# A change to a kernel

A Trainium2 kernel in Tile for eight cores. Each change is traced through the code before it is run; then its result is given, and at the end why.

## The inputs

From the reference program:

~~~python
kernel_name = 'mk_hybrid_d1_jaxref_r8_5093e1'
~~~

The reference program's inputs, by name, type and shape, before any split over the cores:

~~~text
L0_attn_a_x: bfloat16 [8, 256, 128]
L0_attn_a_Win: bfloat16 [128, 512]
L0_attn_a_bin: bfloat16 [512]
L0_attn_a_Wx: bfloat16 [256, 40]
L0_attn_a_bx: bfloat16 [40]
L0_attn_a_Wdt: bfloat16 [8, 256]
L0_attn_a_bdt: bfloat16 [256]
L0_attn_a_A_log: bfloat16 [256, 16]
L0_attn_a_Dp: bfloat16 [256]
L0_attn_a_Wout: bfloat16 [256, 128]
L0_attn_a_bout: bfloat16 [128]
L0_attn_b_ternary_factor_u: bfloat16 [1024, 128]
L0_attn_b_ternary_factor_v: bfloat16 [1024, 128]
L0_ffn_Wp1: bfloat16 [128, 128]
L0_ffn_bp1: bfloat16 [128]
L0_ffn_Wp2: bfloat16 [128, 8]
L0_ffn_bp2: bfloat16 [8]
L0_ffn_W1: bfloat16 [8, 128, 256]
L0_ffn_b1: bfloat16 [8, 256]
L0_ffn_W2: bfloat16 [8, 256, 128]
L0_ffn_b2: bfloat16 [8, 128]
L0_ffn_Wo: bfloat16 [128, 128]
L0_ffn_bo: bfloat16 [128]
~~~

## The kernel

This version passes the check below.

~~~python
import concourse.bass as bass
import concourse.tile as tile
from concourse import mybir
AF = mybir.ActivationFunctionType
ALU = mybir.AluOpType
ET = mybir.EngineType
BF = mybir.dt.bfloat16
HF = mybir.dt.float16
F32 = mybir.dt.float32
U32 = mybir.dt.uint32
FL = "p a b -> p (a b)"
def input_shard_spec():
    return {"L0_attn_a_x": (("core_a", "core_b", "hbm"), None, None)}
def kernel(tc, ins, outs):
    nc = tc.nc
    W = {k.replace("L0_attn_a_", "a_").replace("L0_attn_b_", "b_").replace("L0_ffn_", "f_"): v for k, v in ins.items()}
    with (
        tc.sbuf_pool(name="const", bufs=1) as cp,
        tc.sbuf_pool(name="work", bufs=1) as wp,
        tc.psum_pool(name="psum", bufs=1) as pp,
        tc.tile_pool(name="dram", bufs=1, space=bass.MemoryType.DRAM) as dp,
    ):
        with tc.manual_schedule(engines={ET.PE, ET.Activation, ET.DVE, ET.Pool, ET.SP}):
            _body(tc, nc, W, outs[0], cp, wp, pp, dp)
def _body(tc, nc, W, out, cp, wp, pp, dp):
    V, S, G, T = nc.vector, nc.scalar, nc.gpsimd, nc.tensor
    def ct(shape, dt, name):
        return cp.tile(shape, dt, name=name)
    def wt(shape, dt, name, bufs=1):
        return wp.tile(shape, dt, name=name, tag=name, bufs=bufs)
    def bank(name, dt=F32, n=512):
        return pp.tile([128, n], dt, name=name, tag="w", bufs=3)
    def acc(name):
        return pp.tile([128, 512], F32, name=name, tag="acc", bufs=1)
    def big(name, dt=F32, n=1024):
        return pp.tile([128, n], dt, name=name, tag="F", bufs=2)
    def load(name, shape, src):
        t = ct(shape, BF, name)
        nc.sync.dma_start(out=t[:], in_=src)
        return t
    x0 = load("x0", [128, 2, 128], W["a_x"][0].rearrange("(p b) d -> p b d", b=2))
    win = load("win", [128, 512], W["a_Win"][:, :])
    binr = load("binr", [1, 512], W["a_bin"][None, :])
    wx = load("wx", [128, 2, 40], W["a_Wx"].rearrange("(k p) n -> p k n", p=128))
    bxr = load("bxr", [1, 40], W["a_bx"][None, :])
    wds = ct([65, 256], BF, "wds")
    V.memset(wds[:], 0.0)
    nc.sync.dma_start(out=wds[0:8, :], in_=W["a_Wdt"][:, :])
    nc.sync.dma_start(out=wds[32:40, :], in_=W["a_Wdt"][:, :])
    nc.sync.dma_start(out=wds[64:65, :], in_=W["a_bdt"][None, :])
    alog = load("alog", [128, 2, 16], W["a_A_log"].rearrange("(k p) n -> p k n", p=128))
    with nc.allow_non_contiguous_dma(reason="small column load"):
        dpar = load("dpar", [128, 2], W["a_Dp"].rearrange("(k p) -> p k", p=128))
    un = load("un", [128, 8, 128], W["b_ternary_factor_u"].rearrange("(k p) d -> p k d", p=128))
    vn = load("vn", [128, 8, 128], W["b_ternary_factor_v"].rearrange("(k p) d -> p k d", p=128))
    wout = load("wout", [128, 2, 128], W["a_Wout"].rearrange("(k p) n -> p k n", p=128))
    boutr = load("boutr", [1, 2, 128], W["a_bout"][None, None, :].broadcast_to([1, 2, 128]))
    idf = ct([128, 128], F32, "idf")
    G.memset(idf[:], 0.0)
    G.affine_select(out=idf[:], in_=idf[:], compare_op=ALU.not_equal, fill=1.0, base=0, pattern=[[-1, 128]], channel_multiplier=1)
    S.preload_act_table_set("exp_and_others")
    ones = ct([1, 256], BF, "ones")
    V.memset(ones[:], 1.0)
    ones32 = ct([1, 256], F32, "ones32")
    V.memset(ones32[:], 1.0)
    onec = ct([128, 1], HF, "onec")
    V.memset(onec[:], 1.0)
    mhalf = ct([128, 2], F32, "mhalf")
    V.memset(mhalf[:], -0.5)
    zrow = ct([1, 256], BF, "zrow")
    V.memset(zrow[:], 0.0)
    lomat = ct([128, 2, 128], BF, "lomat")
    V.memset(lomat[:], 0.0)
    idh = ct([128, 128], HF, "idh")
    V.tensor_copy(out=idh[:], in_=idf[:])
    idb = ct([128, 128], BF, "idb")
    V.tensor_copy(out=idb[:], in_=idf[:])
    dps = wt([65, 256], HF, "dps")
    V.memset(dps[:], 0.0)
    V.memset(dps[64:65, :], 1.0)
    da = wt([128, 2, 16, 256], F32, "da")
    def warm(n):
        ps = bank("warm")
        for _ in range(n):
            T.matmul(ps[:, :128], lhsT=idb[:], rhs=idb[:], start=True, stop=True)
    warm(20)
    G.memset(da[:, :, :, 0:1], 0.0)
    def layernorm(xt, xn):
        st = wt([128, 2, 6], F32, "st")
        mv = wt([128, 2, 2], F32, "mv")
        rs = wt([128, 2], F32, "rs")
        for b in (1, 0):
            V.bn_stats(out=st[:, b, :], in_=xt[:, b, :])
        for b in (1, 0):
            V.bn_aggr(out=mv[:, b, :], in_=st[:, b, :])
        V.tensor_scalar(out=rs[:], in0=mv[:, :, 1], scalar1=1e-5, scalar2=None, op0=ALU.add)
        G.tensor_tensor(out=rs[:], in0=rs[:], in1=mhalf[:], op=ALU.pow)
        for b in (1, 0):
            V.tensor_scalar(out=xn[:, b, :], in0=xt[:, b, :], scalar1=mv[:, b, 0:1], scalar2=rs[:, b : b + 1], op0=ALU.subtract, op1=ALU.mult)
    xn = wt([128, 2, 128], F32, "xn1")
    layernorm(x0, xn)
    wxh = ct([128, 2, 40], BF, "wxh")
    G.tensor_scalar(out=wxh[:], in0=wx[:], scalar1=0.5, scalar2=1.0, op0=ALU.mult, op1=ALU.mult)
    wxf = ct([128, 2, 16], F32, "wxf")
    G.tensor_scalar(out=wxf[:], in0=wx[:, :, 24:40], scalar1=0.5, scalar2=1.0, op0=ALU.mult, op1=ALU.mult)
    bxf = ct([1, 16], F32, "bxf")
    G.tensor_copy(out=bxf[:], in_=bxr[:, 24:40])
    dph = ct([128, 2], F32, "dph")
    G.tensor_scalar(out=dph[:], in0=dpar[:], scalar1=0.5, scalar2=1.0, op0=ALU.mult, op1=ALU.mult)
    xnT = wt([128, 256], HF, "xn1T")
    xnTv = xnT[:].rearrange("d (p b) -> d b p", b=2)
    xnlo = wt([128, 1], HF, "xn1lo")
    xs_ps = [bank("xs_ps"), bank("xs_ps")]
    for k in range(2):
        T.matmul(xs_ps[k][:, :256], lhsT=binr[:, k * 128 : k * 128 + 128], rhs=ones[:], start=True, stop=False)
    pts = {}
    for b in (1, 0):
        pts[b] = big("pt")
        T.transpose(out=pts[b][:, :128], in_=xn[:, b, :], identity=idf[:])
    V.tensor_copy(out=xnTv[:, 1, :], in_=pts[1][:, :128])
    S.copy(out=xnTv[:, 0, :], in_=pts[0][:, :128])
    V.tensor_tensor(out=xnlo[:], in0=pts[1][:, 127:128], in1=xnT[:, 255:256], op=ALU.subtract)
    th = wt([128, 2, 256], F32, "th")
    xs2 = wt([128, 2, 256], HF, "xs2")
    xsl = wt([128, 2], F32, "xsl")
    xslo = wt([128, 2], HF, "xslo")
    for k in range(2):
        T.matmul(xs_ps[k][:, :256], lhsT=win[:, k * 128 : k * 128 + 128], rhs=xnT[:], start=False, stop=False)
        T.matmul(xs_ps[k][:, 255:256], lhsT=win[:, k * 128 : k * 128 + 128], rhs=xnlo[:], start=False, stop=True)
    warm(2)
    xp_ps = bank("xp_ps")
    T.matmul(xp_ps[:40, :256], lhsT=bxr[:], rhs=ones[:], start=True, stop=False)
    z_ps = big("z_ps")
    def mm_z(k):
        c = 256 + k * 128
        T.matmul(z_ps[:, k * 512 : k * 512 + 256], lhsT=binr[:, c : c + 128], rhs=ones[:], start=True, stop=False)
        T.matmul(z_ps[:, k * 512 : k * 512 + 256], lhsT=win[:, c : c + 128], rhs=xnT[:], start=False, stop=False)
        T.matmul(z_ps[:, k * 512 + 255 : k * 512 + 256], lhsT=win[:, c : c + 128], rhs=xnlo[:], start=False, stop=True)
    mm_z(0)
    zv = z_ps[:].rearrange("p (k c) -> p k c", k=2)[:, :, :256]
    z2 = wt([128, 2, 256], F32, "z2")
    zt = wt([128, 2, 256], F32, "zt")
    for k in range(2):
        S.activation(out=th[:, k, :], in_=xs_ps[k][:, :256], func=AF.Tanh, scale=0.5)
    aexp = ct([128, 2, 16], F32, "aexp")
    S.activation(out=aexp[:], in_=alog[:], func=AF.Exp)
    S.activation(out=zt[:, 0, :], in_=zv[:, 0, :], func=AF.Tanh, scale=0.5)
    for k in range(2):
        V.scalar_tensor_tensor(out=xs2[:, k, :], in0=th[:, k, :], scalar=1.0, in1=xs_ps[k][:, :256], op0=ALU.add, op1=ALU.mult)
        V.scalar_tensor_tensor(out=xsl[:, k : k + 1], in0=th[:, k, 255:256], scalar=1.0, in1=xs_ps[k][:, 255:256], op0=ALU.add, op1=ALU.mult)
    V.tensor_tensor(out=xslo[:], in0=xsl[:], in1=xs2[:, :, 255], op=ALU.subtract)
    for k in range(2):
        T.matmul(xp_ps[:40, :256], lhsT=wxh[:, k, :], rhs=xs2[:, k, :], start=False, stop=False)
    for k in range(2):
        T.matmul(xp_ps[:40, 255:256], lhsT=wxh[:, k, :], rhs=xslo[:, k : k + 1], start=False, stop=(k == 1))
    mm_z(1)
    bp = big("bp")
    T.matmul(bp[:, 0:32], lhsT=ones[:, :128], rhs=bxr[:, None, 8:24].broadcast_to([1, 2, 16]), start=True, stop=False)
    for b in range(2):
        for k in range(2):
            T.matmul(bp[:, b * 16 : b * 16 + 16], lhsT=xs2[:, k, b * 128 : (b + 1) * 128], rhs=wxh[:, k, 8:24], start=False, stop=(b == 1 and k == 1))
    V.tensor_copy(out=dps[0:8, :], in_=xp_ps[:8, :256])
    V.tensor_tensor(out=dps[32:40, :], in0=xp_ps[:8, :256], in1=dps[0:8, :], op=ALU.subtract)
    bt = wt([128, 32], F32, "bt")
    V.tensor_copy(out=bt[:], in_=bp[:, 0:32])
    xpT = wt([40, 256], HF, "xpT")
    S.copy(out=xpT[:], in_=xp_ps[:40, :256])
    S.activation(out=zt[:, 1, :], in_=zv[:, 1, :], func=AF.Tanh, scale=0.5)
    S.preload_act_table_set("natural_log_exp_and_others")
    cdr = dp.tile([16, 256], HF, name="cdr")
    nc.sync.dma_start(out=cdr[:], in_=xpT[24:40, :])
    cbc = wt([128, 16, 256], HF, "cbc")
    nc.sync.dma_start(out=cbc[:], in_=cdr[:][None, :, :].broadcast_to([128, 16, 256]))
    wp1 = load("wp1", [128, 128], W["f_Wp1"][:, :])
    wp2 = load("wp2", [128, 8], W["f_Wp2"][:, :])
    bp1r = load("bp1r", [1, 128], W["f_bp1"][None, :])
    bp2r = load("bp2r", [1, 8], W["f_bp2"][None, :])
    w1 = load("w1", [128, 8, 256], W["f_W1"].rearrange("e h f -> h e f"))
    b1r = load("b1r", [1, 8, 256], W["f_b1"][None, :, :])
    w2 = load("w2", [128, 8, 2, 128], W["f_W2"].rearrange("e (k p) h -> p e k h", p=128))
    b2r = load("b2r", [1, 8, 128], W["f_b2"][None, :, :])
    wo = load("wo", [128, 128], W["f_Wo"][:, :])
    bor = load("bor", [1, 2, 128], W["f_bo"][None, None, :].broadcast_to([1, 2, 128]))
    delta = wt([128, 2, 256], F32, "delta")
    dx = wt([128, 2, 256], HF, "dx")
    dta = wt([128, 2, 256], F32, "dta")
    dxT = wt([128, 2, 256], HF, "dxT")
    warm(3)
    dt_ps = [bank("dt_ps"), bank("dt_ps")]
    for k in range(2):
        T.matmul(dt_ps[k][:, :256], lhsT=wds[:, k * 128 : (k + 1) * 128], rhs=dps[:], start=True, stop=True)
    T.matmul(bp[:, 512:528], lhsT=ones32[:, :128], rhs=bxf[:], start=True, stop=False)
    for k in range(2):
        T.matmul(bp[:, 512:528], lhsT=xsl[:, k : k + 1].broadcast_to([128, 128]), rhs=wxf[:, k, :], start=False, stop=(k == 1))
    clast = wt([128, 16], F32, "clast")
    aneg = ct([128, 2, 16], F32, "aneg")
    V.tensor_scalar(out=aneg[:], in0=aexp[:], scalar1=-1.0, scalar2=None, op0=ALU.mult)
    V.scalar_tensor_tensor(out=z2[:], in0=zt[:], scalar=1.0, in1=zv, op0=ALU.add, op1=ALU.mult)
    V.tensor_copy(out=clast[:], in_=bp[:, 512:528])
    dg = wt([128, 2, 16, 128], HF, "dg")
    def diag(n0, nn):
        for b in range(2):
            G.affine_select(
                out=dg[:, b, n0 : n0 + nn, :],
                in_=bt[:, b * 16 + n0 : b * 16 + n0 + nn, None].broadcast_to([128, nn, 128]),
                compare_op=ALU.is_equal, fill=0.0, base=0, pattern=[[0, nn], [-1, 128]], channel_multiplier=1,
            )
    diag(0, 2)
    diag(2, 2)
    dpd = ct([128, 2, 128], BF, "dpd")
    for k in range(2):
        G.affine_select(out=dpd[:, k, :], in_=dph[:, k : k + 1].broadcast_to([128, 128]), compare_op=ALU.is_equal, fill=0.0, base=0, pattern=[[-1, 128]], channel_multiplier=1)
    for g in range(1, 4):
        diag(g * 4, 4)
    def sp_act(k):
        S.activation(out=dta[:, k, :], in_=dt_ps[k][:, :256], func=AF.Abs)
        S.activation(out=dta[:, k, :], in_=dta[:, k, :], func=AF.Exp, scale=-1.0)
        S.activation(out=dta[:, k, :], in_=dta[:, k, :], func=AF.Ln, bias=1.0)
    def sp_dx(k):
        V.scalar_tensor_tensor(out=delta[:, k, :], in0=dt_ps[k][:, :256], scalar=0.0, in1=dta[:, k, :], op0=ALU.max, op1=ALU.add)
        V.scalar_tensor_tensor(out=dx[:, k, :], in0=xs2[:, k, :], scalar=0.5, in1=delta[:, k, :], op0=ALU.mult, op1=ALU.mult)
    def sp_dxT(k):
        pt = bank("ptx", HF, 1024)
        for b in range(2):
            T.transpose(out=pt[:, b * 128 : (b + 1) * 128], in_=dx[:, k, b * 128 : (b + 1) * 128], identity=idh[:])
        V.tensor_copy(out=dxT[:, :, k * 128 : (k + 1) * 128], in_=pt[:, 0:256].rearrange("p (a b) -> p a b", a=2))
    hs = wt([128, 2, 16, 256], F32, "hs")
    hc = wt([128, 2, 16, 256], BF, "hc")
    ysum = wt([128, 2], F32, "ysum")
    ysc = wt([128, 16], F32, "ysc")
    groups = [(0, 0, 2, 2), (0, 2, 2, 2), (0, 4, 4, 4), (0, 8, 4, 4), (0, 12, 4, 4), (1, 0, 4, 4), (1, 4, 4, 4), (1, 8, 4, 3), (1, 12, 3, 2), (1, 15, 1, 0)]
    Fs = {}
    def g_exp(i):
        k, g0, gn, _ = groups[i]
        for n in range(g0, g0 + gn):
            S.activation(out=da[:, k, n, 1:], in_=delta[:, k, 1:], func=AF.Exp, scale=aneg[:, k, n : n + 1])
    def g_dbx(i):
        k, g0, gn, _ = groups[i]
        Fs[i] = big("dbx")
        for j in range(gn):
            for b in range(2):
                T.matmul(Fs[i][:, j * 256 + b * 128 : j * 256 + b * 128 + 128], lhsT=dxT[:, b, k * 128 : (k + 1) * 128], rhs=dg[:, b, g0 + j, :], start=True, stop=True)
    def g_scan(i):
        k, g0, gn, _ = groups[i]
        gs = slice(g0, g0 + gn)
        V.tensor_tensor_scan(out=hs[:, k, gs, :].rearrange(FL), data0=da[:, k, gs, :].rearrange(FL), data1=Fs[i][:, : gn * 256], initial=0.0, op0=ALU.mult, op1=ALU.add)
    def g_hc(i):
        k, g0, gn, pn = groups[i]
        if pn:
            G.tensor_tensor(out=hc[:, k, g0 : g0 + pn, :], in0=hs[:, k, g0 : g0 + pn, :], in1=cbc[:, g0 : g0 + pn, :], op=ALU.mult)
        if pn < gn:
            V.tensor_tensor(out=hc[:, k, g0 + pn : g0 + gn, :], in0=hs[:, k, g0 + pn : g0 + gn, :], in1=cbc[:, g0 + pn : g0 + gn, :], op=ALU.mult)
    def g_sum(i):
        k, g0, gn, pn = groups[i]
        ns = list(range(g0 + pn, g0 + gn)) + list(range(g0, g0 + pn))
        for n in ns:
            T.matmul(y_ps[k][:, :256], lhsT=idb[:], rhs=hc[:, k, n, :], start=False, stop=(i in (4, len(groups) - 1) and n == ns[-1]))
    sp_act(0)
    sp_dx(0)
    g_exp(0)
    warm(6)
    sp_dxT(0)
    g_dbx(0)
    g_exp(1)
    g_dbx(1)
    y_ps = [acc("y_ps"), None]
    def y_init(k):
        if y_ps[k] is None:
            y_ps[k] = bank("y_ps")
        T.matmul(y_ps[k][:, :256], lhsT=dpd[:, k, :], rhs=xs2[:, k, :], start=True, stop=False)
    y_init(0)
    g_scan(0)
    g_exp(2)
    uT = ct([128, 1024], BF, "uT")
    vT = ct([128, 1024], BF, "vT")
    def uvt(src, dst):
        ps = bank("uvt", BF, 1024)
        for k in range(8):
            T.transpose(out=ps[:, k * 128 : (k + 1) * 128], in_=src[:, k, :], identity=idb[:])
        S.mul(out=dst[:], in_=ps[:], mul=1.0 / 32)
    wouth = ct([128, 2, 128], BF, "wouth")
    yz = wt([128, 2, 2, 128], BF, "yz")
    yl = wt([128, 2], F32, "yl")
    wp1f = ct([128, 128], F32, "wp1f")
    wp2f = ct([128, 8], F32, "wp2f")
    bp1f = ct([1, 128], F32, "bp1f")
    bp2f = ct([1, 8], F32, "bp2f")
    bos = ct([1, 2, 128], BF, "bos")
    pb = "d (p b) -> d b p"
    def last_sum(k):
        V.tensor_tensor_reduce(out=ysc[:], in0=hs[:, k, :, 255], in1=clast[:], scale=1.0, scalar=0.0, op0=ALU.mult, op1=ALU.add, accum_out=ysum[:, k : k + 1])
        V.scalar_tensor_tensor(out=yl[:, k : k + 1], in0=xsl[:, k : k + 1], scalar=dph[:, k : k + 1], in1=ysum[:, k : k + 1], op0=ALU.mult, op1=ALU.add)
    def y_out(k):
        last_sum(k)
        V.tensor_tensor(out=yz[:, k, :, :], in0=z2[:, k, :].rearrange(pb, b=2), in1=y_ps[k][:, :256].rearrange(pb, b=2), op=ALU.mult)
        V.scalar_tensor_tensor(out=lomat[:, k, 127:128], in0=yl[:, k : k + 1], scalar=z2[:, k, 255:256], in1=yz[:, k, 1, 127:128], op0=ALU.mult, op1=ALU.subtract)
    o_ps = None
    def o_mm(k):
        for b in range(2):
            T.matmul(o_ps[:, b * 128 : (b + 1) * 128], lhsT=yz[:, k, b, :], rhs=wouth[:, k, :], start=False, stop=False)
        T.matmul(o_ps[:, 128:256], lhsT=lomat[:, k, :], rhs=wouth[:, k, :], start=False, stop=(k == 1))
    n = len(groups)
    for i in range(1, n):
        if i + 1 < n:
            g_dbx(i + 1)
        if i == 1:
            sp_act(1)
        if i + 2 < n:
            g_exp(i + 2)
        g_scan(i)
        if i == 2:
            sp_dx(1)
        if i == 3:
            sp_dxT(1)
            y_init(1)
        g_hc(i - 1)
        if i >= 3:
            g_sum(i - 3)
        if i == 4:
            uvt(un, uT)
            G.tensor_scalar(out=wouth[:], in0=wout[:], scalar1=0.5, scalar2=1.0, op0=ALU.mult, op1=ALU.mult)
        if i == 5:
            uvt(vn, vT)
        if i == 7:
            S.preload_act_table_set("gelu_and_others")
            S.copy(out=wp1f[:], in_=wp1[:])
            S.copy(out=wp2f[:], in_=wp2[:])
            S.copy(out=bp1f[:], in_=bp1r[:])
            S.copy(out=bp2f[:], in_=bp2r[:])
            S.mul(out=bos[:], in_=bor[:], mul=1.0 / 64)
        if i == 8:
            y_out(0)
            o_ps = bank("o_ps")
            T.matmul(o_ps[:, :256], lhsT=ones[:, :128], rhs=boutr[:].rearrange(FL), start=True, stop=False)
            o_mm(0)
    g_hc(n - 1)
    for i in (n - 3, n - 2, n - 1):
        g_sum(i)
    y_out(1)
    o_mm(1)
    x1 = wt([128, 2, 128], F32, "x1")
    V.tensor_tensor(out=x1[:].rearrange(FL), in0=x0[:].rearrange(FL), in1=o_ps[:, :256], op=ALU.add)
    def ffn(xt, xo):
        xn = wt([128, 2, 128], F32, "xnf")
        layernorm(xt, xn)
        base = wt([128, 2, 128], F32, "base")
        G.tensor_tensor(out=base[:], in0=xt[:], in1=xn[:], op=ALU.add)
        xl = wt([128, 1], F32, "xl")
        warm(14)
        xnT = wt([128, 256], HF, "xnfT")
        pts = {}
        for b in (1, 0):
            pts[b] = big("ptf")
            T.transpose(out=pts[b][:, :128], in_=xn[:, b, :], identity=idf[:])
        V.tensor_copy(out=xl[:], in_=pts[1][:, 127:128])
        V.tensor_copy(out=xnT[:, 128:256], in_=pts[1][:, :128])
        S.copy(out=xnT[:, 0:128], in_=pts[0][:, :128])
        rp = bank("rp")
        T.matmul(rp[:, 0:1], lhsT=bp1f[:], rhs=ones32[:, 0:1], start=True, stop=False)
        T.matmul(rp[:, 0:1], lhsT=wp1f[:], rhs=xl[:], start=False, stop=True)
        h1 = wt([128, 1], F32, "h1")
        S.activation(out=h1[:], in_=rp[:, 0:1], func=AF.Gelu)
        lp = bank("lp")
        T.matmul(lp[:1, 0:8], lhsT=ones32[:, 0:1], rhs=bp2f[:], start=True, stop=False)
        T.matmul(lp[:1, 0:8], lhsT=h1[:], rhs=wp2f[:], start=False, stop=True)
        mx = wt([1, 8], F32, "mx")
        ix = wt([1, 8], U32, "ix")
        V.max(out=mx[:], in_=lp[:1, 0:8])
        V.max_index(out=ix[:], in_max=mx[:], in_values=lp[:1, 0:8])
        op = acc("op")
        T.matmul(op[:, :256], lhsT=ones[:, :128], rhs=bos[:].rearrange(FL), start=True, stop=False)
        warm(5)
        e = T.value_load(ix[0:1, 0:1], min_val=0, max_val=7)
        w1v = w1[:].rearrange("p e f -> p (e f)")
        b1v = b1r[:].rearrange("p e f -> p (e f)")
        w2v = w2[:].rearrange("p e k h -> p (e k h)")
        b2v = b2r[:].rearrange("p e f -> p (e f)")
        hps = [bank("hp"), bank("hp")]
        hT = wt([128, 2, 256], HF, "hT")
        for k in range(2):
            T.matmul(hps[k][:, :256], lhsT=w1v[:, bass.ds(e * 256 + k * 128, 128)], rhs=xnT[:], start=True, stop=False)
            T.matmul(hps[k][:, :256], lhsT=b1v[:, bass.ds(e * 256 + k * 128, 128)], rhs=ones[:], start=False, stop=True)
            S.activation(out=hT[:, k, :], in_=hps[k][:, :256], func=AF.Gelu)
        warm(3)
        rr = big("rr")
        T.matmul(rr[:, :256], lhsT=b2v[:, bass.ds(e * 128, 128)], rhs=ones[:], start=True, stop=False)
        for k in range(2):
            T.matmul(rr[:, :256], lhsT=w2v[:, bass.ds(e * 256 + k * 128, 128)], rhs=hT[:, k, :], start=False, stop=(k == 1))
        rT = wt([128, 256], HF, "rT")
        V.tensor_scalar(out=rT[:], in0=rr[:, :256], scalar1=1.0 / 64, scalar2=None, op0=ALU.mult)
        warm(4)
        for b in range(2):
            T.matmul(op[:, b * 128 : (b + 1) * 128], lhsT=rT[:, b * 128 : (b + 1) * 128], rhs=wo[:], start=False, stop=(b == 1))
        V.scalar_tensor_tensor(out=xo[:].rearrange(FL), in0=op[:, :256], scalar=0.3 * 64, in1=base[:].rearrange(FL), op0=ALU.mult, op1=ALU.add)
    x2 = wt([128, 2, 128], F32, "x2")
    ffn(x1, x2)
    xn = wt([128, 2, 128], HF, "xn3")
    layernorm(x2, xn)
    qT = wt([128, 256], HF, "qT")
    warm(18)
    pts = {}
    for b in (1, 0):
        pts[b] = big("pt3", HF, 2048)
        T.transpose(out=pts[b][:, :128], in_=xn[:, b, :], identity=idh[:])
    V.tensor_copy(out=qT[:, 128:256], in_=pts[1][:, :128])
    S.copy(out=qT[:, 0:128], in_=pts[0][:, :128])
    quv = wt([128, 8, 2, 256], HF, "quv")
    uvn = wt([128, 8, 2, 2, 128], HF, "uvn")
    q1 = wt([128, 8, 2, 256], HF, "q1")
    sums = wt([128, 2, 8], F32, "sums")
    gp = acc("gp")
    tqs = {}
    def p_quv(k):
        ks = slice(k * 128, (k + 1) * 128)
        ps = bank("quv_ps")
        T.matmul(ps[:, 0:256], lhsT=uT[:, ks], rhs=qT[:], start=True, stop=True)
        T.matmul(ps[:, 256:512], lhsT=vT[:, ks], rhs=qT[:], start=True, stop=True)
        V.tensor_copy(out=quv[:, k, :, :].rearrange(FL), in_=ps[:])
    def p_uvn(k, eng):
        ps = bank("uvn_ps")
        ks = slice(k * 128, (k + 1) * 128)
        for b in range(2):
            for j, w in enumerate((uT, vT)):
                c = j * 256 + b * 128
                T.matmul(ps[:, c : c + 128], lhsT=qT[:, b * 128 : (b + 1) * 128], rhs=w[:, ks], start=True, stop=True)
        eng(out=uvn[:, k, :, :, :].rearrange("p a b c -> p (a b c)"), in_=ps[:])
    def p_F(k, j):
        Fp = big("Fp")
        for b in range(2):
            for hh in range(2):
                pr = slice(hh * 64, hh * 64 + 64)
                c = hh * 512 + b * 256
                T.matmul(Fp[:, c : c + 256], lhsT=quv[pr, k, j, b * 128 : b * 128 + 128], rhs=quv[pr, k, 1 - j, :], start=True, stop=True)
        tq = wt([128, 2, 2, 256], HF, f"tq{j}", bufs=3)
        S.activation(out=tq[:].rearrange("p a b c -> p (a b c)"), in_=Fp[:], func=AF.Tanh, scale=0.5)
        tqs[k, j] = tq
    def p_qp(k, j):
        ps = bank("qp")
        for b in range(2):
            for hh in range(2):
                T.matmul(ps[hh * 64 : hh * 64 + 64, 0:256], lhsT=uvn[:, k, j, b, hh * 64 : hh * 64 + 64], rhs=tqs[k, j][:, hh, b, :], start=(b == 0), stop=(b == 1))
        V.tensor_scalar(out=q1[:, k, j, :], in0=ps[:, :256], scalar1=sums[:, j, k : k + 1], scalar2=None, op0=ALU.add)
    def p_gp(k):
        for j, w in ((1, un), (0, vn)):
            for b in range(2):
                bs = slice(b * 128, b * 128 + 128)
                T.matmul(gp[:, bs], lhsT=q1[:, k, j, bs], rhs=w[:, k, :], start=False, stop=(k == 7 and j == 0 and b == 1))
    ps_u, ps_v = bank("quv_u"), bank("quv_v")
    T.matmul(ps_u[:, 0:256], lhsT=uT[:, 0:128], rhs=qT[:], start=True, stop=True)
    T.matmul(ps_v[:, 0:256], lhsT=vT[:, 0:128], rhs=qT[:], start=True, stop=True)
    V.tensor_copy(out=quv[:, 0, 0, :], in_=ps_u[:, 0:256])
    S.copy(out=quv[:, 0, 1, :], in_=ps_v[:, 0:256])
    p_uvn(0, S.copy)
    p_quv(1)
    p_F(0, 0)
    p_F(0, 1)
    qs_ps = bank("qs_ps")
    for b in range(2):
        T.matmul(qs_ps[:, 0:1], lhsT=xn[:, b, :], rhs=onec[:], start=(b == 0), stop=(b == 1))
    qsb = wt([128, 1], HF, "qsb")
    V.tensor_copy(out=qsb[:], in_=qs_ps[:, 0:1])
    T.matmul(gp[:, :256], lhsT=ones[:, :128], rhs=zrow[:], start=True, stop=False)
    p_uvn(1, V.tensor_copy)
    p_quv(2)
    sp = bank("sp")
    for k in range(8):
        ks = slice(k * 128, (k + 1) * 128)
        T.matmul(sp[:, k : k + 1], lhsT=uT[:, ks], rhs=qsb[:], start=True, stop=True)
        T.matmul(sp[:, 8 + k : 9 + k], lhsT=vT[:, ks], rhs=qsb[:], start=True, stop=True)
    V.tensor_copy(out=sums[:].rearrange(FL), in_=sp[:, :16])
    for k in range(8):
        if k < 7:
            p_F(k + 1, 0)
        if k > 0:
            p_qp(k - 1, 1)
        p_qp(k, 0)
        if k < 7:
            p_F(k + 1, 1)
        if k < 5:
            p_quv(k + 3)
        if k < 6:
            p_uvn(k + 2, V.tensor_copy)
        if k > 0:
            p_gp(k - 1)
    p_qp(7, 1)
    p_gp(7)
    x3 = wt([128, 2, 128], F32, "x3")
    V.scalar_tensor_tensor(out=x3[:].rearrange(FL), in0=gp[:, :256], scalar=1.0 / 64, in1=x2[:].rearrange(FL), op0=ALU.mult, op1=ALU.add)
    x4 = wt([128, 2, 128], BF, "x4")
    ffn(x3, x4)
    every = wt([128, 8, 256], BF, "every")
    with tc.collective(replica_groups=[list(range(8))], shared_outs=[every[:]], sems=1) as cc:
        (recv,) = cc.sems
        cc.remote_dma_broadcast_einops(every[:], x4[:].rearrange(FL), remote_sem=recv, repeat="R p f -> S p R f")
        cc.wait_inc(recv, 16, acquire=[every[:]])
    nc.sync.dma_start(out=out[:, :, :].rearrange("r (p b) d -> p r (b d)", b=2), in_=every[:])
~~~

## The check

Each version is built for the chip and then run in the instruction-level simulator with its race detector on. The run must end, and the outputs must be finite and agree with the reference within bounds. A version can fail by a data race, a semaphore race, a deadlock, NaN or inf, wrong values, a read of memory that it has not written, or a refusal by the build. The simulator fills memory that was never written with NaN and refuses most reads of bytes that still belong to an earlier tile. Tile gives a tile its slot at its first write; tiles of one tag take their slots in the order in which the code first writes them, while other ready work may be reordered; a deadlock over slots is found when the kernel is built.

## Change 1, to the kernel above

~~~diff
--- before.py
+++ after.py
@@ -65,9 +65,9 @@
     V.memset(ones32[:], 1.0)
     onec = ct([128, 1], HF, "onec")
     V.memset(onec[:], 1.0)
-    mhalf = ct([128, 2], F32, "mhalf")
-    V.memset(mhalf[:], -0.5)
-    zrow = ct([1, 256], BF, "zrow")
+    avg = ct([128, 128], F32, "avg")
+    V.memset(avg[:], 1.0 / 128)
+    zrow = ct([1, 257], BF, "zrow")
     V.memset(zrow[:], 0.0)
     lomat = ct([128, 2, 128], BF, "lomat")
     V.memset(lomat[:], 0.0)
@@ -85,7 +85,9 @@
             T.matmul(ps[:, :128], lhsT=idb[:], rhs=idb[:], start=True, stop=True)
     warm(20)
     G.memset(da[:, :, :, 0:1], 0.0)
-    def layernorm(xt, xn):
+    def rstd(out, var):
+        G.tensor_scalar(out=out, in0=var, scalar1=1e-5, scalar2=-0.5, op0=ALU.add, op1=ALU.pow)
+    def ln_stats(xt):
         st = wt([128, 2, 6], F32, "st")
         mv = wt([128, 2, 2], F32, "mv")
         rs = wt([128, 2], F32, "rs")
@@ -93,12 +95,13 @@
             V.bn_stats(out=st[:, b, :], in_=xt[:, b, :])
         for b in (1, 0):
             V.bn_aggr(out=mv[:, b, :], in_=st[:, b, :])
-        V.tensor_scalar(out=rs[:], in0=mv[:, :, 1], scalar1=1e-5, scalar2=None, op0=ALU.add)
-        G.tensor_tensor(out=rs[:], in0=rs[:], in1=mhalf[:], op=ALU.pow)
+        rstd(rs[:], mv[:, :, 1])
+        return mv, rs
+    def ln_apply(xt, xn, mv, rs):
         for b in (1, 0):
             V.tensor_scalar(out=xn[:, b, :], in0=xt[:, b, :], scalar1=mv[:, b, 0:1], scalar2=rs[:, b : b + 1], op0=ALU.subtract, op1=ALU.mult)
     xn = wt([128, 2, 128], F32, "xn1")
-    layernorm(x0, xn)
+    ln_apply(x0, xn, *ln_stats(x0))
     wxh = ct([128, 2, 40], BF, "wxh")
     G.tensor_scalar(out=wxh[:], in0=wx[:], scalar1=0.5, scalar2=1.0, op0=ALU.mult, op1=ALU.mult)
     wxf = ct([128, 2, 16], F32, "wxf")
@@ -113,13 +116,18 @@
     xs_ps = [bank("xs_ps"), bank("xs_ps")]
     for k in range(2):
         T.matmul(xs_ps[k][:, :256], lhsT=binr[:, k * 128 : k * 128 + 128], rhs=ones[:], start=True, stop=False)
-    pts = {}
+    z_ps = big("z_ps")
+    for k in range(2):
+        c = 256 + k * 128
+        T.matmul(z_ps[:, k * 512 : k * 512 + 256], lhsT=binr[:, c : c + 128], rhs=ones[:], start=True, stop=False)
+    xp_ps = bank("xp_ps")
+    T.matmul(xp_ps[:40, :256], lhsT=bxr[:], rhs=ones[:], start=True, stop=False)
+    pt = big("pt")
     for b in (1, 0):
-        pts[b] = big("pt")
-        T.transpose(out=pts[b][:, :128], in_=xn[:, b, :], identity=idf[:])
-    V.tensor_copy(out=xnTv[:, 1, :], in_=pts[1][:, :128])
-    S.copy(out=xnTv[:, 0, :], in_=pts[0][:, :128])
-    V.tensor_tensor(out=xnlo[:], in0=pts[1][:, 127:128], in1=xnT[:, 255:256], op=ALU.subtract)
+        T.transpose(out=pt[:, (1 - b) * 512 : (1 - b) * 512 + 128], in_=xn[:, b, :], identity=idf[:])
+    V.tensor_copy(out=xnTv[:, 1, :], in_=pt[:, :128])
+    S.copy(out=xnTv[:, 0, :], in_=pt[:, 512:640])
+    V.tensor_tensor(out=xnlo[:], in0=pt[:, 127:128], in1=xnT[:, 255:256], op=ALU.subtract)
     th = wt([128, 2, 256], F32, "th")
     xs2 = wt([128, 2, 256], HF, "xs2")
     xsl = wt([128, 2], F32, "xsl")
@@ -127,16 +135,10 @@
     for k in range(2):
         T.matmul(xs_ps[k][:, :256], lhsT=win[:, k * 128 : k * 128 + 128], rhs=xnT[:], start=False, stop=False)
         T.matmul(xs_ps[k][:, 255:256], lhsT=win[:, k * 128 : k * 128 + 128], rhs=xnlo[:], start=False, stop=True)
-    warm(2)
-    xp_ps = bank("xp_ps")
-    T.matmul(xp_ps[:40, :256], lhsT=bxr[:], rhs=ones[:], start=True, stop=False)
-    z_ps = big("z_ps")
-    def mm_z(k):
+    for k in range(2):
         c = 256 + k * 128
-        T.matmul(z_ps[:, k * 512 : k * 512 + 256], lhsT=binr[:, c : c + 128], rhs=ones[:], start=True, stop=False)
         T.matmul(z_ps[:, k * 512 : k * 512 + 256], lhsT=win[:, c : c + 128], rhs=xnT[:], start=False, stop=False)
         T.matmul(z_ps[:, k * 512 + 255 : k * 512 + 256], lhsT=win[:, c : c + 128], rhs=xnlo[:], start=False, stop=True)
-    mm_z(0)
     zv = z_ps[:].rearrange("p (k c) -> p k c", k=2)[:, :, :256]
     z2 = wt([128, 2, 256], F32, "z2")
     zt = wt([128, 2, 256], F32, "zt")
@@ -144,7 +146,8 @@
         S.activation(out=th[:, k, :], in_=xs_ps[k][:, :256], func=AF.Tanh, scale=0.5)
     aexp = ct([128, 2, 16], F32, "aexp")
     S.activation(out=aexp[:], in_=alog[:], func=AF.Exp)
-    S.activation(out=zt[:, 0, :], in_=zv[:, 0, :], func=AF.Tanh, scale=0.5)
+    S.activation(out=zt[:], in_=zv, func=AF.Tanh, scale=0.5)
+    S.preload_act_table_set("natural_log_exp_and_others")
     for k in range(2):
         V.scalar_tensor_tensor(out=xs2[:, k, :], in0=th[:, k, :], scalar=1.0, in1=xs_ps[k][:, :256], op0=ALU.add, op1=ALU.mult)
         V.scalar_tensor_tensor(out=xsl[:, k : k + 1], in0=th[:, k, 255:256], scalar=1.0, in1=xs_ps[k][:, 255:256], op0=ALU.add, op1=ALU.mult)
@@ -153,7 +156,6 @@
         T.matmul(xp_ps[:40, :256], lhsT=wxh[:, k, :], rhs=xs2[:, k, :], start=False, stop=False)
     for k in range(2):
         T.matmul(xp_ps[:40, 255:256], lhsT=wxh[:, k, :], rhs=xslo[:, k : k + 1], start=False, stop=(k == 1))
-    mm_z(1)
     bp = big("bp")
     T.matmul(bp[:, 0:32], lhsT=ones[:, :128], rhs=bxr[:, None, 8:24].broadcast_to([1, 2, 16]), start=True, stop=False)
     for b in range(2):
@@ -165,15 +167,12 @@
     V.tensor_copy(out=bt[:], in_=bp[:, 0:32])
     xpT = wt([40, 256], HF, "xpT")
     S.copy(out=xpT[:], in_=xp_ps[:40, :256])
-    S.activation(out=zt[:, 1, :], in_=zv[:, 1, :], func=AF.Tanh, scale=0.5)
-    S.preload_act_table_set("natural_log_exp_and_others")
     cdr = dp.tile([16, 256], HF, name="cdr")
     nc.sync.dma_start(out=cdr[:], in_=xpT[24:40, :])
     cbc = wt([128, 16, 256], HF, "cbc")
     nc.sync.dma_start(out=cbc[:], in_=cdr[:][None, :, :].broadcast_to([128, 16, 256]))
     wp1 = load("wp1", [128, 128], W["f_Wp1"][:, :])
     wp2 = load("wp2", [128, 8], W["f_Wp2"][:, :])
-    bp1r = load("bp1r", [1, 128], W["f_bp1"][None, :])
     bp2r = load("bp2r", [1, 8], W["f_bp2"][None, :])
     w1 = load("w1", [128, 8, 256], W["f_W1"].rearrange("e h f -> h e f"))
     b1r = load("b1r", [1, 8, 256], W["f_b1"][None, :, :])
@@ -181,6 +180,12 @@
     b2r = load("b2r", [1, 8, 128], W["f_b2"][None, :, :])
     wo = load("wo", [128, 128], W["f_Wo"][:, :])
     bor = load("bor", [1, 2, 128], W["f_bo"][None, None, :].broadcast_to([1, 2, 128]))
+    cols = ct([128, 4], BF, "cols")
+    with nc.allow_non_contiguous_dma(reason="small column load"):
+        nc.sync.dma_start(out=cols[:, 0:1], in_=W["a_x"][0, 255, :][:, None])
+        nc.sync.dma_start(out=cols[:, 1:2], in_=W["a_bout"][:, None])
+        nc.sync.dma_start(out=cols[:, 2:3], in_=W["f_bo"][:, None])
+        nc.sync.dma_start(out=cols[:, 3:4], in_=W["f_bp1"][:, None])
     delta = wt([128, 2, 256], F32, "delta")
     dx = wt([128, 2, 256], HF, "dx")
     dta = wt([128, 2, 256], F32, "dta")
@@ -218,12 +223,17 @@
         S.activation(out=dta[:, k, :], in_=dta[:, k, :], func=AF.Ln, bias=1.0)
     def sp_dx(k):
         V.scalar_tensor_tensor(out=delta[:, k, :], in0=dt_ps[k][:, :256], scalar=0.0, in1=dta[:, k, :], op0=ALU.max, op1=ALU.add)
-        V.scalar_tensor_tensor(out=dx[:, k, :], in0=xs2[:, k, :], scalar=0.5, in1=delta[:, k, :], op0=ALU.mult, op1=ALU.mult)
+        V.tensor_tensor(out=dx[:, k, :], in0=xs2[:, k, :], in1=delta[:, k, :], op=ALU.mult)
+    def sp_pool(k):
+        rl = wt([128, 256], F32, "rl")
+        S.activation(out=rl[:], in_=dt_ps[k][:, :256], func=AF.Relu)
+        G.tensor_tensor(out=delta[:, k, :], in0=rl[:], in1=dta[:, k, :], op=ALU.add)
+        G.tensor_tensor(out=dx[:, k, :], in0=xs2[:, k, :], in1=delta[:, k, :], op=ALU.mult)
     def sp_dxT(k):
         pt = bank("ptx", HF, 1024)
         for b in range(2):
             T.transpose(out=pt[:, b * 128 : (b + 1) * 128], in_=dx[:, k, b * 128 : (b + 1) * 128], identity=idh[:])
-        V.tensor_copy(out=dxT[:, :, k * 128 : (k + 1) * 128], in_=pt[:, 0:256].rearrange("p (a b) -> p a b", a=2))
+        V.tensor_scalar(out=dxT[:, :, k * 128 : (k + 1) * 128], in0=pt[:, 0:256].rearrange("p (a b) -> p a b", a=2), scalar1=0.5, scalar2=None, op0=ALU.mult)
     hs = wt([128, 2, 16, 256], F32, "hs")
     hc = wt([128, 2, 16, 256], BF, "hc")
     ysum = wt([128, 2], F32, "ysum")
@@ -281,35 +291,53 @@
     wouth = ct([128, 2, 128], BF, "wouth")
     yz = wt([128, 2, 2, 128], BF, "yz")
     yl = wt([128, 2], F32, "yl")
+    bout32 = ct([128, 1], F32, "bout32")
+    jm = ct([128, 128], F32, "jm")
+    G.tensor_scalar(out=jm[:], in0=idf[:], scalar1=1.0, scalar2=-1.0 / 128, op0=ALU.mult, op1=ALU.add)
     wp1f = ct([128, 128], F32, "wp1f")
     wp2f = ct([128, 8], F32, "wp2f")
-    bp1f = ct([1, 128], F32, "bp1f")
     bp2f = ct([1, 8], F32, "bp2f")
     bos = ct([1, 2, 128], BF, "bos")
     pb = "d (p b) -> d b p"
     def last_sum(k):
         V.tensor_tensor_reduce(out=ysc[:], in0=hs[:, k, :, 255], in1=clast[:], scale=1.0, scalar=0.0, op0=ALU.mult, op1=ALU.add, accum_out=ysum[:, k : k + 1])
         V.scalar_tensor_tensor(out=yl[:, k : k + 1], in0=xsl[:, k : k + 1], scalar=dph[:, k : k + 1], in1=ysum[:, k : k + 1], op0=ALU.mult, op1=ALU.add)
-    def y_out(k):
-        last_sum(k)
-        V.tensor_tensor(out=yz[:, k, :, :], in0=z2[:, k, :].rearrange(pb, b=2), in1=y_ps[k][:, :256].rearrange(pb, b=2), op=ALU.mult)
-        V.scalar_tensor_tensor(out=lomat[:, k, 127:128], in0=yl[:, k : k + 1], scalar=z2[:, k, 255:256], in1=yz[:, k, 1, 127:128], op0=ALU.mult, op1=ALU.subtract)
     o_ps = None
     def o_mm(k):
         for b in range(2):
             T.matmul(o_ps[:, b * 128 : (b + 1) * 128], lhsT=yz[:, k, b, :], rhs=wouth[:, k, :], start=False, stop=False)
         T.matmul(o_ps[:, 128:256], lhsT=lomat[:, k, :], rhs=wouth[:, k, :], start=False, stop=(k == 1))
+    woutj = ct([128, 2, 128], F32, "woutj")
+    woj = ct([128, 128], F32, "woj")
+    cb = ct([128, 2], F32, "cb")
+    cj = ct([128, 2], F32, "cj")
+    bp1c = ct([128, 1], F32, "bp1c")
+    rsum = wt([128, 3], F32, "rsum")
+    def centre():
+        for k in range(2):
+            S.activation(out=woutj[:, k, :], in_=wout[:, k, :], func=AF.Identity, scale=0.5, accum_out=rsum[:, k : k + 1])
+        S.activation(out=woj[:], in_=wo[:], func=AF.Identity, accum_out=rsum[:, 2:3])
+        S.mul(out=rsum[:], in_=rsum[:], mul=-1.0 / 128)
+        for k in range(2):
+            S.activation(out=woutj[:, k, :], in_=woutj[:, k, :], func=AF.Identity, bias=rsum[:, k : k + 1])
+        S.activation(out=woj[:], in_=woj[:], func=AF.Identity, bias=rsum[:, 2:3])
+        S.copy(out=bp1c[:], in_=cols[:, 3:4])
+        S.mul(out=cb[:, 1:2], in_=cols[:, 2:3], mul=0.3)
+        S.activation(out=cb[:, 0:1], in_=cols[:, 0:1], func=AF.Identity, bias=bout32[:])
+        ps = big("cj")
+        T.matmul(ps[:, 0:2], lhsT=jm[:], rhs=cb[:], start=True, stop=True)
+        S.copy(out=cj[:], in_=ps[:, 0:2])
+    ysb = wt([128, 256], F32, "ysb")
     n = len(groups)
     for i in range(1, n):
         if i + 1 < n:
             g_dbx(i + 1)
         if i == 1:
             sp_act(1)
+            sp_pool(1)
         if i + 2 < n:
             g_exp(i + 2)
         g_scan(i)
-        if i == 2:
-            sp_dx(1)
         if i == 3:
             sp_dxT(1)
             y_init(1)
@@ -325,41 +353,52 @@
             S.preload_act_table_set("gelu_and_others")
             S.copy(out=wp1f[:], in_=wp1[:])
             S.copy(out=wp2f[:], in_=wp2[:])
-            S.copy(out=bp1f[:], in_=bp1r[:])
             S.copy(out=bp2f[:], in_=bp2r[:])
             S.mul(out=bos[:], in_=bor[:], mul=1.0 / 64)
+            S.copy(out=bout32[:], in_=cols[:, 1:2])
         if i == 8:
-            y_out(0)
+            S.copy(out=ysb[:], in_=y_ps[0][:, :256])
             o_ps = bank("o_ps")
             T.matmul(o_ps[:, :256], lhsT=ones[:, :128], rhs=boutr[:].rearrange(FL), start=True, stop=False)
-            o_mm(0)
     g_hc(n - 1)
+    G.tensor_tensor(out=yz[:, 0, :, :], in0=z2[:, 0, :].rearrange(pb, b=2), in1=ysb[:].rearrange(pb, b=2), op=ALU.mult)
+    centre()
     for i in (n - 3, n - 2, n - 1):
         g_sum(i)
-    y_out(1)
+    ylz = wt([128, 2], F32, "ylz")
+    last_sum(0)
+    last_sum(1)
+    V.tensor_tensor(out=ylz[:], in0=yl[:], in1=z2[:, :, 255], op=ALU.mult)
+    def router_in(xc):
+        sq = wt([128, 1], F32, "sq")
+        V.tensor_tensor(out=sq[:], in0=xc, in1=xc, op=ALU.mult)
+        rt = big("rt")
+        T.matmul(rt[:, 0:1], lhsT=avg[:], rhs=sq[:], start=True, stop=True)
+        T.matmul(rt[:, 512:513], lhsT=wp1f[:], rhs=xc, start=True, stop=True)
+        return rt
+    def router_h(rt, rsr):
+        V.tensor_copy(out=rsr[:], in_=rt[:, 0:1])
+        rstd(rsr[:], rsr[:])
+        h1 = wt([128, 1], F32, "h1")
+        S.activation(out=h1[:], in_=rt[:, 512:513], func=AF.Gelu, scale=rsr[:], bias=bp1c[:])
+        return h1
+    oc = big("oc")
+    for k in range(2):
+        T.matmul(oc[:, 0:1], lhsT=woutj[:, k, :], rhs=ylz[:, k : k + 1], start=(k == 0), stop=(k == 1))
+    xc1 = wt([128, 1], F32, "xc1")
+    V.tensor_tensor(out=xc1[:], in0=oc[:, 0:1], in1=cj[:, 0:1], op=ALU.add)
+    rt1 = router_in(xc1[:])
+    V.tensor_tensor(out=lomat[:, 0, 127:128], in0=ylz[:, 0:1], in1=yz[:, 0, 1, 127:128], op=ALU.subtract)
+    o_mm(0)
+    V.tensor_tensor(out=yz[:, 1, :, :], in0=z2[:, 1, :].rearrange(pb, b=2), in1=y_ps[1][:, :256].rearrange(pb, b=2), op=ALU.mult)
+    rsr1 = wt([128, 1], F32, "rsr1")
+    h1 = router_h(rt1, rsr1)
+    V.tensor_tensor(out=lomat[:, 1, 127:128], in0=ylz[:, 1:2], in1=yz[:, 1, 1, 127:128], op=ALU.subtract)
     o_mm(1)
     x1 = wt([128, 2, 128], F32, "x1")
     V.tensor_tensor(out=x1[:].rearrange(FL), in0=x0[:].rearrange(FL), in1=o_ps[:, :256], op=ALU.add)
-    def ffn(xt, xo):
-        xn = wt([128, 2, 128], F32, "xnf")
-        layernorm(xt, xn)
-        base = wt([128, 2, 128], F32, "base")
-        G.tensor_tensor(out=base[:], in0=xt[:], in1=xn[:], op=ALU.add)
-        xl = wt([128, 1], F32, "xl")
-        warm(14)
-        xnT = wt([128, 256], HF, "xnfT")
-        pts = {}
-        for b in (1, 0):
-            pts[b] = big("ptf")
-            T.transpose(out=pts[b][:, :128], in_=xn[:, b, :], identity=idf[:])
-        V.tensor_copy(out=xl[:], in_=pts[1][:, 127:128])
-        V.tensor_copy(out=xnT[:, 128:256], in_=pts[1][:, :128])
-        S.copy(out=xnT[:, 0:128], in_=pts[0][:, :128])
-        rp = bank("rp")
-        T.matmul(rp[:, 0:1], lhsT=bp1f[:], rhs=ones32[:, 0:1], start=True, stop=False)
-        T.matmul(rp[:, 0:1], lhsT=wp1f[:], rhs=xl[:], start=False, stop=True)
-        h1 = wt([128, 1], F32, "h1")
-        S.activation(out=h1[:], in_=rp[:, 0:1], func=AF.Gelu)
+    def ffn(xt, xo, h1):
+        mv, rs = ln_stats(xt)
         lp = bank("lp")
         T.matmul(lp[:1, 0:8], lhsT=ones32[:, 0:1], rhs=bp2f[:], start=True, stop=False)
         T.matmul(lp[:1, 0:8], lhsT=h1[:], rhs=wp2f[:], start=False, stop=True)
@@ -367,9 +406,19 @@
         ix = wt([1, 8], U32, "ix")
         V.max(out=mx[:], in_=lp[:1, 0:8])
         V.max_index(out=ix[:], in_max=mx[:], in_values=lp[:1, 0:8])
+        xn = wt([128, 2, 128], F32, "xnf")
+        ln_apply(xt, xn, mv, rs)
+        base = wt([128, 2, 128], F32, "base")
+        G.tensor_tensor(out=base[:], in0=xt[:], in1=xn[:], op=ALU.add)
         op = acc("op")
         T.matmul(op[:, :256], lhsT=ones[:, :128], rhs=bos[:].rearrange(FL), start=True, stop=False)
-        warm(5)
+        warm(8)
+        xnT = wt([128, 256], HF, "xnfT")
+        pt = big("ptf")
+        for b in (1, 0):
+            T.transpose(out=pt[:, (1 - b) * 512 : (1 - b) * 512 + 128], in_=xn[:, b, :], identity=idf[:])
+        V.tensor_copy(out=xnT[:, 128:256], in_=pt[:, :128])
+        S.copy(out=xnT[:, 0:128], in_=pt[:, 512:640])
         e = T.value_load(ix[0:1, 0:1], min_val=0, max_val=7)
         w1v = w1[:].rearrange("p e f -> p (e f)")
         b1v = b1r[:].rearrange("p e f -> p (e f)")
@@ -392,10 +441,20 @@
         for b in range(2):
             T.matmul(op[:, b * 128 : (b + 1) * 128], lhsT=rT[:, b * 128 : (b + 1) * 128], rhs=wo[:], start=False, stop=(b == 1))
         V.scalar_tensor_tensor(out=xo[:].rearrange(FL), in0=op[:, :256], scalar=0.3 * 64, in1=base[:].rearrange(FL), op0=ALU.mult, op1=ALU.add)
+        return rr
     x2 = wt([128, 2, 128], F32, "x2")
-    ffn(x1, x2)
+    rr2 = ffn(x1, x2, h1)
+    rl2 = wt([128, 1], F32, "rl2")
+    xc2 = wt([128, 1], F32, "xc2")
     xn = wt([128, 2, 128], HF, "xn3")
-    layernorm(x2, xn)
+    mv, rs = ln_stats(x2)
+    V.tensor_copy(out=rl2[:], in_=rr2[:, 255:256])
+    rc = bank("rc")
+    T.matmul(rc[:, 0:1], lhsT=woj[:], rhs=rl2[:], start=True, stop=True)
+    V.scalar_tensor_tensor(out=xc2[:], in0=xc1[:], scalar=rsr1[:, 0:1], in1=xc1[:], op0=ALU.mult, op1=ALU.add)
+    V.tensor_tensor(out=xc2[:], in0=xc2[:], in1=cj[:, 1:2], op=ALU.add)
+    V.scalar_tensor_tensor(out=xc2[:], in0=rc[:, 0:1], scalar=0.3, in1=xc2[:], op0=ALU.mult, op1=ALU.add)
+    ln_apply(x2, xn, mv, rs)
     qT = wt([128, 256], HF, "qT")
     warm(18)
     pts = {}
@@ -444,7 +503,8 @@
         for j, w in ((1, un), (0, vn)):
             for b in range(2):
                 bs = slice(b * 128, b * 128 + 128)
-                T.matmul(gp[:, bs], lhsT=q1[:, k, j, bs], rhs=w[:, k, :], start=False, stop=(k == 7 and j == 0 and b == 1))
+                T.matmul(gp[:, bs], lhsT=q1[:, k, j, bs], rhs=w[:, k, :], start=False, stop=False)
+            T.matmul(gp[:, 256:257], lhsT=w[:, k, :], rhs=q1[:, k, j, 255:256], start=False, stop=(k == 7 and j == 0))
     ps_u, ps_v = bank("quv_u"), bank("quv_v")
     T.matmul(ps_u[:, 0:256], lhsT=uT[:, 0:128], rhs=qT[:], start=True, stop=True)
     T.matmul(ps_v[:, 0:256], lhsT=vT[:, 0:128], rhs=qT[:], start=True, stop=True)
@@ -459,7 +519,7 @@
         T.matmul(qs_ps[:, 0:1], lhsT=xn[:, b, :], rhs=onec[:], start=(b == 0), stop=(b == 1))
     qsb = wt([128, 1], HF, "qsb")
     V.tensor_copy(out=qsb[:], in_=qs_ps[:, 0:1])
-    T.matmul(gp[:, :256], lhsT=ones[:, :128], rhs=zrow[:], start=True, stop=False)
+    T.matmul(gp[:, :257], lhsT=ones[:, :128], rhs=zrow[:], start=True, stop=False)
     p_uvn(1, V.tensor_copy)
     p_quv(2)
     sp = bank("sp")
@@ -480,14 +540,24 @@
             p_quv(k + 3)
         if k < 6:
             p_uvn(k + 2, V.tensor_copy)
-        if k > 0:
+        if 0 < k < 7:
             p_gp(k - 1)
     p_qp(7, 1)
+    p_gp(6)
     p_gp(7)
+    gc = wt([128, 1], F32, "gc")
+    V.tensor_copy(out=gc[:], in_=gp[:, 256:257])
+    gj = big("gj")
+    T.matmul(gj[:, 0:1], lhsT=jm[:], rhs=gc[:], start=True, stop=True)
     x3 = wt([128, 2, 128], F32, "x3")
     V.scalar_tensor_tensor(out=x3[:].rearrange(FL), in0=gp[:, :256], scalar=1.0 / 64, in1=x2[:].rearrange(FL), op0=ALU.mult, op1=ALU.add)
+    xc3 = wt([128, 1], F32, "xc3")
+    V.scalar_tensor_tensor(out=xc3[:], in0=gj[:, 0:1], scalar=1.0 / 64, in1=xc2[:], op0=ALU.mult, op1=ALU.add)
+    rt2 = router_in(xc3[:])
+    rsr2 = wt([128, 1], F32, "rsr2")
+    h1 = router_h(rt2, rsr2)
     x4 = wt([128, 2, 128], BF, "x4")
-    ffn(x3, x4)
+    ffn(x3, x4, h1)
     every = wt([128, 8, 256], BF, "every")
     with tc.collective(replica_groups=[list(range(8))], shared_outs=[every[:]], sems=1) as cc:
         (recv,) = cc.sems
~~~

### Trace

1. Hunks in order.
- `mhalf` goes; `avg` [128,128] F32 arrives; `zrow` widens to 257.
- `layernorm` splits into `ln_stats`, `rstd` (Pool `tensor_scalar`, add then pow) and `ln_apply`.
- The `z_ps` and `xp_ps` bias matmuls move ahead of the transposes. The two `pt` tiles become one, in tag F, using columns 0 and 512.
- `mm_z` is unrolled, one tanh covers `zt`, and the table preload moves up.
- `bp1r` goes; `cols` [128,4] takes four column DMAs.
- The factor 0.5 moves from `dx` to `dxT`; `sp_pool(1)` replaces `sp_dx(1)`.
- `centre`, `jm`, `woutj`, `woj`, `cb`, `cj` and `ysb` are new; `y_out` goes.
- The router runs on a centred column: `oc`, `router_in`, `router_h`, `xc1`, `xc2`, `xc3`.
- `ffn` takes `h1` and returns `rr`. `gp` gains column 256, and `p_gp` is re-indexed.

2. Tag F at the start. First writes run `z_ps`, `pt`, `bp`. Does `bp` need the slot of `z_ps`? The last reader of `z_ps` is the `z2` operation on Vector, which sits after `V.tensor_copy(out=bt[:], in_=bp[:, 0:32])`. Strict rotation would therefore be a cycle. In the passing version, tag w has `ptx`, `y_ps[1]`, `uvt`, `uvt`, `o_ps`; strict rotation over three slots would put `o_ps` on the live `y_ps[1]`, whose sums come later on TensorE. That program could not have run, so slots come from whatever is free. `bp` takes the slot of `pt`, freed by the `xnTv` copies and `xnlo`, all issued earlier.

3. Tag w at the start: warm, `xs_ps`, `xs_ps`, `xp_ps`. The fourth takes warm's slot, which has no reader. The later warm(3) and `dt_ps` follow the `xs2`, `xsl`, `dps` and `xpT` reads. None of those waits on a later TensorE instruction.

4. Are open accumulation groups disturbed? `z_ps` uses columns 0 and 512, two different 2 KiB banks, and each bank gets one start. `xs_ps[0]`, `xs_ps[1]` and `xp_ps` are separate banks. `pt` holds its transposes at 0 and 512, again two banks, so the Vector copy of one and the Scalar copy of the other do not share a bank. The Trainium skill says a first matmul clears bits over its whole bank and written quadrants only; no other group is in those banks.

5. Table sets. The merged tanh precedes `preload_act_table_set("natural_log_exp_and_others")`; after it come copy, Abs, Exp, Ln and the new Relu. Relu is a cheap filler function present in every set. At i=7, `g_exp(9)` is issued before the gelu preload, and `centre` afterwards uses only Identity, copy and mul.

6. `sp_pool(1)`. Scalar writes `rl` from `dt_ps[1]` in PSUM; Pool reads `rl`, `dta`, `xs2` and `delta`, all SBUF, so Pool touches no PSUM. `sp_dxT(1)` at i=3 and `g_exp(5)`, also at i=3, read results issued at i=1. `dx` is now twice its former value and `dxT` multiplies by 0.5: the product is unchanged, and for k=0 the same `sp_dxT` applies. No factor is lost.

7. `cols`. Column 0 is token 255 of this core's row, column 1 `a_bout`, column 2 `f_bo`, column 3 `f_bp1`. Token 255 is p=127, b=1 in `x0`. All four columns are written before Scalar reads them at i=7 and in `centre`. `bout32` is written at i=7 and read as bias in `centre`, issued after the loop.

8. `centre`. `woutj` is 0.5·wout with the row sum in `rsum`; scaled by -1/128 and added as bias, it removes the mean over the output dimension. `woj` likewise. `jm` is I - 1/128, symmetric, so `ps` is centred `cb`. Could PSUM "cj" block? The live F tiles are dbx 8 and 9; `g_scan(8)` is already issued and waits on nothing after the cj matmul. `oc` and `rt` then take slots freed by the Scalar copy and by scan 9. Neither forms a loop.

9. `ysb` at i=8. `y_ps[0]` gets its last sum from `g_sum(4)` at i=7. The copy frees "acc" for `op`. Pool makes `yz[:, 0]` from SBUF data, and `wouth` was made at i=4.

10. Router value. `ylz` is yl·z2 at token 255; `oc` contracts it with `woutj`, and `xc1` adds centred x plus bout: exactly x1 minus its mean for that token. `avg` times `sq` gives the variance on every partition; `rsr` is its root inverse; Gelu(rsr·wp1ᵀxc + bp1c) matches the old `h1`. `rt` columns 0 and 512 lie in separate banks. `rstd(rsr[:], rsr[:])` is SBUF on Pool.

11. Queue order there. TensorE: cj, last sums, `oc`, `rt1`, `o_mm(0)`, `o_mm(1)`, `lp`. Vector: last sums, `xc1`, `sq`, `lomat` 0, `yz` 1, `rsr` copy, `lomat` 1, `x1`, stats, max. Each wait points to an instruction earlier in the other queue's list; `lp` needs `h1`, which needs `rsr`, issued before `x1`. The two lists interleave without a cycle.

12. `xc2`. x2 = x1 + xn + 0.3(bo + r·wo). The code adds `xc1`·rsr1 + `xc1`, `cj[:, 1:2]` and 0.3·`rc`. `rr2[:, 255:256]` is b=1, p=127, the right token. No F tile is allocated between `rr` and this read; `rc` is tag w. The tile is still its own.

13. `gp`. The zero matmul covers 257 columns and `zrow` has 257. Column 256 sums `w[:, k, :]` against `q1[:, k, j, 255:256]`, giving [d,1]; `q1` column 255 is the same token. `0 < k < 7` yields `p_gp(0)` to `p_gp(5)`, then 6 and 7: eight calls. `gj` and `xc3` apply the same 1/64.

14. One-buffer tiles. `mv` and `rs` are held across `ln_apply`, but each next `ln_stats` comes after it. `h1` of the first router is read by `lp` before the second is written. Names removed (`mhalf`, `bp1r`, `bp1f`, `xl`, `y_out`, `layernorm`) have no remaining use.

15. Space. Work tiles come to about 168,200 bytes, const to about 37,200, together about 205,400 against about 208 KiB: a margin of roughly 7.4 KiB.

16. Weighing. No fault found. The riskiest new access is `bp`, which must take the slot of `pt` while `z_ps` lives; `V.tensor_tensor(out=xnlo[:], in0=pt[:, 127:128], ...)` closes it. Smaller doubts are Pool's add-then-pow form and the accumulator output of Identity, on whose build rules the Trainium skill does not say more. The forecast is a pass.

Verdict before the run: it passes the check (chance of passing: 86 in 100).

### Result

The version was refused by the build.

~~~text
AssertionError: tensor_scalar on nc.gpsimd: op0=add and op1=pow must each be one of bypass, add, subtract, mult, max, min, is_equal, is_gt, is_ge, is_le, is_lt, the Pool engine's TENSOR_SCALAR op set (neuron-cc: NCC_IXCG966 "Instruction engine check failed (Pool)"; a bit-vector op pair is a Vector-engine-only form there, NCC_IBIR766). not_equal and the bit-vector ops run on nc.vector.tensor_scalar; divide, pow, mod and abs_max on neither engine's tensor_scalar
~~~

## Trying a fix

The message refuses `tensor_scalar` on `nc.gpsimd` with `op0=add` and `op1=pow`. Add is in the list it prints for Pool; pow is not, and the message says pow runs on neither engine's `tensor_scalar`. The pair stands only in the new `rstd`, which is called by `ln_stats` for [128, 2] and by `router_h` for [128, 1]. Change 1 fused there the Vector add and the Pool `tensor_tensor` with `pow` of the passing version, and removed `mhalf`. Moving the fused form to Vector would not do. A repair can supply the add alone and a pow through `tensor_tensor` with an exponent tile. Mending `rstd` cures both users; a width argument cuts `mhalf` to one or two columns. The other Pool `tensor_scalar` calls, `jm` included, use only mult and add, both in the list.

~~~diff
--- before.py
+++ after.py
@@ -66,4 +66,6 @@
     onec = ct([128, 1], HF, "onec")
     V.memset(onec[:], 1.0)
+    mhalf = ct([128, 2], F32, "mhalf")
+    V.memset(mhalf[:], -0.5)
     avg = ct([128, 128], F32, "avg")
     V.memset(avg[:], 1.0 / 128)
@@ -86,6 +88,7 @@
     warm(20)
     G.memset(da[:, :, :, 0:1], 0.0)
-    def rstd(out, var):
-        G.tensor_scalar(out=out, in0=var, scalar1=1e-5, scalar2=-0.5, op0=ALU.add, op1=ALU.pow)
+    def rstd(out, var, n):
+        V.tensor_scalar(out=out, in0=var, scalar1=1e-5, scalar2=None, op0=ALU.add)
+        G.tensor_tensor(out=out, in0=out, in1=mhalf[:, 0:n], op=ALU.pow)
     def ln_stats(xt):
         st = wt([128, 2, 6], F32, "st")
@@ -96,5 +99,5 @@
         for b in (1, 0):
             V.bn_aggr(out=mv[:, b, :], in_=st[:, b, :])
-        rstd(rs[:], mv[:, :, 1])
+        rstd(rs[:], mv[:, :, 1], 2)
         return mv, rs
     def ln_apply(xt, xn, mv, rs):
@@ -379,5 +382,5 @@
     def router_h(rt, rsr):
         V.tensor_copy(out=rsr[:], in_=rt[:, 0:1])
-        rstd(rsr[:], rsr[:])
+        rstd(rsr[:], rsr[:], 1)
         h1 = wt([128, 1], F32, "h1")
         S.activation(out=h1[:], in_=rt[:, 512:513], func=AF.Gelu, scale=rsr[:], bias=bp1c[:])
~~~

Both uses of `rstd` now take the two instruction forms that the passing version used, so the refused pair is gone. `mhalf` holds 8 bytes per partition, little against the margin of roughly 7.4 KiB in the trace. The added Vector instruction waits only on earlier Vector work, so it closes no cycle. What remains is a second fault hidden by the early refusal: the accumulator output of `Identity`, the column loads, or the PSUM slots. Chance of passing: 82 in 100.

The patched version passed the check.

The run confirms that only the inverse root stood in the way: the patched version passes the simulator check, though it was not run on a chip. The patch cures the fault and gives up just the fused instruction. The forecast's "waits only on earlier Vector work" is too narrow: in later `ln_stats` calls the add rewrites the one `rs` buffer, which Pool wrote before. No cycle follows, since `ln_apply` had already waited for that write.

## Why change 1 failed

The deciding rule comes from the build's message: an instruction form has its own set of permitted operations on its engine, and both operations of a pair must be in it. Before the change these lines were protected by a different instruction, `G.tensor_tensor` with the exponent as a tensor. The first call of `rstd`, in `ln_stats(x0)`, is likely where the assertion fires; the message names no call.

On a chip. The build refuses this version, so no program exists and nothing reaches a chip.

The trace in hindsight. Step 10 closed `rstd(rsr[:], rsr[:])` with "is SBUF on Pool", testing the memory and never the operation pair. Step 1 had written down "Pool `tensor_scalar`, add then pow" without following it up. Step 16 did name "Pool's add-then-pow form" as a doubt, then left it open and ranked the slot of `bp` above it.

The printed code gave a hint: the passing kernel computed `pow` only as `tensor_tensor` against a memset `mhalf`, while every Pool `tensor_scalar` used `mult` twice. That spelling does not prove the rule; knowledge of the builder's operation set does.

Step 14 listed `mhalf` only as an unused name, not as the operand that carried the legal form. The trace named no second fault, and the run of the patched version showed none.

To carry over. When a change gives an operation to another instruction form or another engine, as here where a Vector add and a Pool `pow` were folded into one `tensor_scalar`, check every operation of the new instruction against the permitted set of that form on that engine; the same operation being legal in `tensor_tensor` does not carry over.
